# A change to a kernel

A Trainium2 kernel in raw Bass. Each change is traced through the code before it is run; then its result is given, and at the end why.

## The inputs

From the reference program:

~~~python
kernel_name = 'mk_macaron_d1_jaxref_r8_14dc1d'
~~~

The reference program's inputs, by name, type and shape:

~~~text
L0_attn_x: float32 [8, 256, 128]
L0_attn_WQ: float32 [128, 128]
L0_attn_bQ: float32 [128]
L0_attn_WK: float32 [128, 128]
L0_attn_bK: float32 [128]
L0_attn_WV: float32 [128, 128]
L0_attn_bV: float32 [128]
L0_attn_WO: float32 [8, 128]
L0_attn_bO: float32 [128]
L0_ffn_W_exp: float32 [128, 512]
L0_ffn_b_exp: float32 [512]
L0_ffn_up_weights: float32 [9, 256, 2, 2]
L0_ffn_up_bias: float32 [512]
L0_ffn_down_weights: float32 [9, 256, 2, 2]
L0_ffn_W_con: float32 [512, 128]
L0_ffn_b_con: float32 [128]
L0_ffn_down_bias: float32 [128]
~~~

## The kernel

This version passes the check below. Parts that the changes do not touch are left out, as marked.

~~~python
import concourse.bass as bass
from concourse import mybir
from contextlib import ExitStack
F32 = mybir.dt.float32
BF16 = mybir.dt.bfloat16
ALU = mybir.AluOpType
ACT = mybir.ActivationFunctionType
AX = mybir.AxisListType
B, S, D, H = 8, 256, 128, 16
DH = D // H
HID = 4 * D
C = HID // D
STAGES = HID.bit_length() - 1
EPS = 1e-5
SCALE = float(DH) ** -0.5
MASKED = -1e30
HH = H // 2
HP = HH // 2
J = S // 64
UNITS = 2 * B
PARTS = 3
ROWS = PARTS * PARTS * DH
VW = 32
MAX_AT = {3: 0, 0: 256, 2: 320}
EXP_AT = {3: 0, 0: 64, 1: 320}
def build(nc, x, WQ, bQ, WK, bK, WV, bV, WO, bO, W_exp, b_exp, up_w, up_b, down_w, W_con, b_con, down_b, out):
    ctx = ExitStack()
    with ctx:
        def sb(name, shape, dt=F32):
            return ctx.enter_context(nc.sbuf_tensor(name, shape, dt))
        def sem(name):
            return ctx.enter_context(nc.semaphore(name))
        X = sb("X", [128, B, 2, D])
        HT = sb("HT", [128, B, C, S])
        XNT = sb("XNT", [128, B, S])
        XN = sb("XN", [128, 2, 2, D])
        XN2T = sb("XN2T", [128, S])
        YS = sb("YS", [128, S])
        ST1 = sb("ST1", [128, 2 * B, 6])
        ST = sb("ST", [128, 2, 6])
        VE = sb("VE", [128, 2])
        MV1 = sb("MV1", [128, B, 2, 2])
        RS1 = sb("RS1", [128, B, 2])
        MV = sb("MV", [128, 2, 2])
        RS = sb("RS", [128, 2])
        POW = sb("POW", [128, B * 2])
        WUP = sb("WUP", [128, 2, HID])
        WDT = sb("WDT", [128, 2, HID])
        TM = sb("TM", [128, 2, HID])
        WDN = sb("WDN", [128, C, D])
        BW = sb("BW", [128, STAGES, 1024])
        PR = BW[:, :, :].rearrange("p s n -> p (s n)").bitcast(BF16)[:, 0:B * 2 * PARTS * S]\
# ... lines 53 to 56 left out
        WQP = sb("WQP", [128, D])
        WKP = sb("WKP", [128, D])
        WOs = sb("WOs", [DH + 1, D])
        BV = sb("BV", [128, D])
        BVP = sb("BVP", [128, D // 2])
        ROW = sb("ROW", [C, 2, D])
        RTM = sb("RTM", [C, 2, D])
        RW = sb("RW", [C, STAGES - 2, 256])
        RCOL = sb("RCOL", [8, D])
        COL = sb("COL", [128, 12])
        CW = sb("CW", [128, 2, 2, 4])
        CT = sb("CT", [128, 3, C])
        BUP = sb("BUP", [128, C])
        BQS = sb("BQS", [128, 1])
        BY = sb("BY", [128, 2])
        IDF = sb("IDF", [128, 128])
        IDB = sb("IDB", [128, 128], BF16)
        TRI = sb("TRI", [128, 2, 128])
        MSK = sb("MSK", [128, 2, 4, 64], BF16)
        QKF = sb("QKF", [128, 2, 2, S])
        RES = sb("RES", [128, 2, 2, S])
        QS = sb("QS", [128, 4, HH, S], BF16)
        KS = sb("KS", [128, 4, HH, S], BF16)
        VA = sb("VA", [128, B, 2 * D])
        OWN = sb("OWN", [128, 2])
        VS = sb("VS", [128, 2, H // 2, J, VW])
        PX = HT[:, 0:5, :, :].rearrange("p b c t -> p (b c t)")\
            .rearrange("p (g k n) -> p g k n", g=2, k=5)
        ONES = sb("ONES", [128, 2], BF16)
        PM = sb("PM", [128, 2, 5, 8])
        NM = sb("NM", [128, HP, J])
        NR = sb("NR", [128, HP * J])
        MP = sb("MP", [128, 8, HP * J], BF16)
        ZC = sb("ZC", [128, HP * J])
        EPSC = sb("EPSC", [128, 2])
        HOLD = sb("HOLD", [128, 1])
        HOLDP = sb("HOLDP", [128, 1])
        MT = sb("MT", [PARTS * HP * J, 128], BF16)
        OT = sb("OT", [128, S])
        RD = sb("RD", [128, 2 * HH])
        ZH = sb("ZH", [128, 2, DH, H])
        Z = sb("Z", [128, 2, DH])
        ZT = sb("ZT", [DH + 1, S])
        P = [ctx.enter_context(nc.psum_tensor(f"P{i}", [128, 512], F32)) for i in range(8)]
        scr_q = nc.dram_tensor("scr_q", [B, ROWS + PARTS, H, S], BF16).ap()
        scr_k = nc.dram_tensor("scr_k", [B, PARTS * DH, H, S], BF16).ap()
# ... lines 103 to 117 left out
        ve3_ready = sem("ve3_ready")
# ... lines 119 to 136 left out
        xn1_ready = sem("xn1_ready")
        t1_done = sem("t1_done")
        xnt1_ready = sem("xnt1_ready")
        up1_done = [sem(f"up1_done{c}") for c in range(C)]
        gelu1_done = [sem(f"gelu1_done{c}") for c in range(C)]
        down1_done = sem("down1_done")
        ys1_ready = sem("ys1_ready")
# ... lines 144 to 148 left out
        xn2_ready = sem("xn2_ready")
        t2_done = sem("t2_done")
        xn2t_ready = sem("xn2t_ready")
# ... lines 152 to 170 left out
        mt_done = sem("mt_done")
        mts_ready = sem("mts_ready")
        m_in = [sem(f"m_in{u}") for u in range(4)]
        s2_done = [sem(f"s2_done{k}") for k in range(5)]
        exp_done = [sem(f"exp_done{k}") for k in range(5)]
        pv_done = sem("pv_done")
        ot_ready = sem("ot_ready")
        ott_done = sem("ott_done")
        rd_ready = sem("rd_ready")
        zh_ready = sem("zh_ready")
# ... lines 181 to 184 left out
        x2_done = sem("x2_done")
        st3 = sem("st3")
        mv3_ready = sem("mv3_ready")
        rs3_ready = sem("rs3_ready")
        xn3_ready = sem("xn3_ready")
        t3_done = sem("t3_done")
        xnt3_ready = sem("xnt3_ready")
        up3_done = [sem(f"up3_done{c}") for c in range(C)]
        gelu3_done = [sem(f"gelu3_done{c}") for c in range(C)]
        down3_done = sem("down3_done")
        ys3_ready = sem("ys3_ready")
        yt3_done = sem("yt3_done")
        out_ready = sem("out_ready")
        out_sent = sem("out_sent")
        CONSTS = 6
        up_flat = up_w.rearrange("s k a c -> s (k a c)")
        down_flat = down_w.rearrange("s k a c -> s (k a c)")
        FIRST, LAST = -2, UNITS + 2
        LOOP_FROM, ROUNDS = 5, 2
        def steps(eng, step):
            for s in range(FIRST, LOOP_FROM):
                step(s, s, 0)
            with eng.Fori(0, ROUNDS) as it:
                for s in range(LOOP_FROM, LOOP_FROM + 4):
                    step(s, it * 4 + s, it)
            for s in range(LOOP_FROM + 4 * ROUNDS, LAST + 1):
                step(s, s, 0)
        def batches(eng, step):
            step(0, 0)
            step(1, 1)
            with eng.Fori(0, B // 2 - 2) as it:
                step(it * 2 + 2, 2)
                step(it * 2 + 3, 3)
            step(B - 2, B - 2)
            step(B - 1, B - 1)
        def one(b):
            return bass.ds(b, 1)
        def xb(b):
            return X[:, one(b), :, :].rearrange("p o u d -> p (o u) d")
        def part(b, i):
            return PR[:, one(b), :, i, :].rearrange("p o q t -> p (o q) t")
        def bank(g, k):
            return (5 * g + k) % 2
        def head(par, hp):
            return HP * par + hp
# ... lines 230 to 232 left out
            def load_x(n):
                half = slice(n * B // 2, (n + 1) * B // 2)
                sp.dma_start(X[:, half, :, :].rearrange("p b u d -> p (b u) d"),
                             x[half].rearrange("b (u p) d -> p (b u) d", p=128)).then_inc(x_in[n], 16)
# ... lines 237 to 255 left out
            def load_unit(u, b, half):
                heads = slice(half * HH, (half + 1) * HH)
                sp.dma_start(QS[0:ROWS + PARTS, u, :, :].rearrange("p h t -> p (h t)"),
                             scr_q[one(b), :, heads, :].rearrange("o r h t -> (o r) (h t)"))\
                  .then_inc(stack_in[u], 16)
                src = scr_k[one(b), :, heads, :].rearrange("o r h t -> o r (h t)")
                sp.dma_start(KS[0:ROWS, u, :, :].rearrange("p h t -> p (h t)"),
                             src.to_broadcast([PARTS, PARTS * DH, HH * S])).then_inc(stack_in[u], 16)
# ... lines 264 to 279 left out
            def step(s, t, it):
                g = s + 3
                if 4 <= g < UNITS:
                    sp.wait_ge(s2_done[4], t)
                    load_unit(g % 4, 2 * it + g // 2, g % 2)
                g = s + 1
                if 0 <= g < UNITS:
                    sp.wait_ge(mts_ready, t + 2)
                    for par in range(2):
                        sp.dma_start(QS[ROWS:ROWS + PARTS, g % 4, HP * par:HP * (par + 1), :]
                                     .rearrange("i h t -> i (h t)"),
                                     MT[:, 64 * par:64 * par + 64]).then_inc(m_in[g % 4], 16)
# ... lines 292 to 298 left out
        def _(pool):
            chain = [0]
            def link(ins):
                chain[0] += 1
                ins.then_inc(pool_chain, 1)
                pool.wait_ge(pool_chain, chain[0])
# ... lines 305 to 319 left out
            for s in range(STAGES - 2):
                w = 2 ** s
                y = ROW[:, s % 2, :].rearrange("p (n a w) -> p n a w", a=2, w=w)
                W = RW[:, s, :].rearrange("p (n w a c) -> p n w a c", w=w, a=2, c=2)
# ... lines 324 to 332 left out
            def rstd1(n):
                half = slice(n * B // 2, (n + 1) * B // 2)
                pool.wait_ge(ln1_stats, n + 1)
                link(pool.tensor_scalar(MV1[:, half, :, 1], MV1[:, half, :, 1], EPS, None, ALU.add))
                link(pool.tensor_tensor(RS1[:, half, :].rearrange("p b u -> p (b u)"),
                                        MV1[:, half, :, 1].rearrange("p b u -> p (b u)"), POW[:, 0:B], ALU.pow))
            def xn1(b, n):
                if n >= 2:
                    pool.wait_ge(t1_done, b - 1)
                xn = XN[:, n % 2, :, :]
                pool.tensor_tensor(xn, xb(b), MV1[:, one(b), :, 0:1].rearrange("p o u c -> p (o u) c")
                                   .to_broadcast([128, 2, D]), ALU.subtract).then_inc(xc1_ready, 1)
                pool.wait_ge(xc1_ready, b + 1)
                pool.tensor_tensor(xn, xn, RS1[:, one(b), :].rearrange("p o u -> p (o u)").unsqueeze(2)
                                   .to_broadcast([128, 2, D]), ALU.mult).then_inc(xn1_ready, 1)
# ... lines 348 to 383 left out
            def rstd2(b):
                pool.wait_ge(mv2_ready, b + 1)
                pool.tensor_tensor(VE[:, :], MV[:, :, 1], EPSC[:, :], ALU.add).then_inc(ve2_ready, 1)
                pool.wait_ge(ve2_ready, b + 1)
                pool.tensor_tensor(RS[:, :], VE[:, :], POW[:, 0:2], ALU.pow).then_inc(rs2_ready, 1)
            def half2(b, n):
                if n + 2 < B:
                    rstd2(b + 2)
                pool.wait_ge(part1_done, b + 1)
                if n >= 2:
                    pool.wait_ge(part3_done, b - 1)
                pool.tensor_tensor(RES[:, n % 2, :, :], QKF[:, n % 2, :, :], part(b, 0), ALU.subtract)\
                    .then_inc(res_ready, 1)
            rstd2(0)
            rstd2(1)
            batches(pool, half2)
            def step(s, t, it):
                b = s // 2
                if s % 2 == 0 and 0 <= b < B:
                    if b >= 2:
                        pool.wait_ge(pv_done, t - 2)
                    pool.tensor_tensor(HOLDP[:, :], ZC[:, 0:1], ZC[:, 0:1], ALU.add)
                    n = H // 2 * J
                    pool.tensor_tensor(VS[:, b % 2, :, :, :].rearrange("p a j (c w) -> p (a j) c w", c=2)[:, :, :, 0:DH],
                                       VA[:, one(2 * it + b), :].rearrange("p o (n d) -> p (o n) d", d=DH)
                                       .unsqueeze(2).to_broadcast([128, n, 2, DH]),
                                       OWN[:, :].unsqueeze(1).unsqueeze(3).to_broadcast([128, n, 2, DH]),
                                       ALU.mult).then_inc(vs_ready, 1)
                g = s + 2
                if 0 <= g < UNITS:
                    nm = NM[:, :, :].rearrange("p a j -> p (a j)")
                    pool.wait_ge(nm_ready, t + 3)
                    if g >= 1:
                        pool.wait_ge(mt_done, t + 2)
                    pool.tensor_tensor(MP[:, 0, :], nm, ZC[:, :], ALU.add).then_inc(mp1, 1)
                    pool.wait_ge(mp1, t + 3)
                    pool.tensor_tensor(NR[:, :], nm, MP[:, 0, :], ALU.subtract).then_inc(mp2, 1)
                    pool.wait_ge(mp2, t + 3)
                    pool.tensor_tensor(MP[:, 1, :], NR[:, :], ZC[:, :], ALU.add).then_inc(mp3, 1)
                    pool.wait_ge(mp3, t + 3)
                    pool.tensor_tensor(MP[:, 2, :], NR[:, :], MP[:, 1, :], ALU.subtract).then_inc(mp_ready, 1)
            pool.wait_ge(vb_ready, B)
            pool.wait_ge(own_ready, 2)
            steps(pool, step)
            with pool.Fori(0, B) as b:
                pool.wait_ge(mv3_ready, b + 1)
                pool.tensor_tensor(VE[:, :], MV[:, :, 1], EPSC[:, :], ALU.add).then_inc(ve3_ready, 1)
                pool.wait_ge(ve3_ready, b + 1)
                pool.tensor_tensor(RS[:, :], VE[:, :], POW[:, 0:2], ALU.pow).then_inc(rs3_ready, 1)
        @block.scalar
        def _(act):
            act.dma_start(ROW[:, 0, :], b_exp.rearrange("(c n) -> c n", c=C)).then_inc(row_in, 16)
            act.dma_start(RW[:, :, :], up_flat[0:STAGES - 2].rearrange("s (c n) -> c s n", c=C))\
                .then_inc(row_in, 16)
            act.dma_start(WDN[:, :, :], W_con.rearrange("(c p) e -> p c e", p=128)).then_inc(wcon_in, 16)
            act.dma_start(RCOL[0:C, :], up_b.rearrange("(c n) -> c n", c=C)).then_inc(rcol_in, 16)
            for n, v in ((4, bQ), (5, bK)):
                act.dma_start(RCOL[n:n + 1, :].rearrange("o (d h) -> o d h", h=H),
                              v.rearrange("(o h d) -> o d h", o=1, h=H),
                               allow_slow_non_contiguous=True).then_inc(rcol_in, 16)
            for n, v in ((6, b_con), (7, down_b)):
                act.dma_start(RCOL[n:n + 1, :], v.rearrange("(o n) -> o n", o=1)).then_inc(rcol_in, 16)
# ... lines 446 to 449 left out
            for dst, of in ((KS, ONES[:, :].bitcast(F32)), (QS, ZC[:, 0:1])):
                dst = dst[:, :, :, :].rearrange("p u h t -> p (u h t)").bitcast(F32)
                act.activation(dst, of.to_broadcast([128, 4 * HH * S // 2]), ACT.Copy).then_inc(fills, 1)
            act.wait_ge(wc_t, 1)
            act.activation(WDT[:, 0, :], P[7][:, :], ACT.Copy).then_inc(wdt_ready, 1)
            act.wait_ge(col_t, 1)
            act.activation(COL[:, 0:12], P[6][:, 0:12], ACT.Copy).then_inc(col_ready, 1)
            act.activation(IDB[:, :], IDF[:, :], ACT.Copy).then_inc(idb_ready, 1)
            act.wait_ge(tri_ready, 2)
            for par in range(2):
                rows = slice(64 * par, 64 * par + 64)
                for m in range(2):
                    act.activation(MSK[rows, m, :, :], TRI[rows, m, 64 * par:64 * par + 64].unsqueeze(1)
                                   .to_broadcast([64, 4, 64]), ACT.Copy).then_inc(msk_ready, 1)
            def gelu(b, c, up_done, gelu_done):
                act.wait_ge(up_done[c], b + 1)
                act.activation(HT[:, one(b), c, :].rearrange("p o t -> p (o t)"), P[1 + c][:, 0:S],
                               ACT.Gelu, bias=BUP[:, c:c + 1]).then_inc(gelu_done[c], 1)
            def xnt(b, t_done, ready):
                act.wait_ge(t_done, b + 1)
                act.activation(XNT[:, one(b), :].rearrange("p o t -> p (o t)"), P[0][:, 0:S], ACT.Copy)\
                   .then_inc(ready, 1)
            def ys(b, down_done, ready):
                act.wait_ge(down_done, b + 1)
                act.activation(YS[:, :], P[5][:, 0:S], ACT.Identity, bias=BY[:, 1:2], scale=0.5)\
                   .then_inc(ready, 1)
            xnt(0, t1_done, xnt1_ready)
            act.wait_ge(bias_ready, 3)
            xnt(1, t1_done, xnt1_ready)
            def gelus1(b, n):
                gelu(b, 0, up1_done, gelu1_done)
                gelu(b, 1, up1_done, gelu1_done)
                if n + 2 < B:
                    xnt(b + 2, t1_done, xnt1_ready)
                gelu(b, 2, up1_done, gelu1_done)
                gelu(b, 3, up1_done, gelu1_done)
            gelus1(0, 0)
            with act.Fori(1, B - 2) as b:
                gelus1(b, 1)
# ... lines 489 to 491 left out
            for dst, w in ((WQP, WQs), (WKP, WKs)):
                act.activation(dst[:, :].rearrange("k (d h) -> k d h", h=H),
                               w[:, :].rearrange("k (h d) -> k d h", h=H), ACT.Copy).then_inc(wqk_ready, 1)
            def ys1(b, first=False):
                if not first:
                    act.wait_ge(yt1_done, b)
                ys(b, down1_done, ys1_ready)
            def xn2t(b, first=False):
                if not first:
                    act.wait_ge(v_done, b)
                act.wait_ge(t2_done, b + 1)
                act.activation(XN2T[:, :], P[0][:, 0:S], ACT.Copy).then_inc(xn2t_ready, 1)
            def qk(b, n):
                if n >= 2:
                    act.wait_ge(res_ready, b - 1)
                if n == 0:
                    act.wait_ge(dn_stage, STAGES)
                act.wait_ge(qk_done, b + 1)
                for m, (bias, scale) in enumerate(((BQS[:, :], SCALE), (COL[:, 9:10], 1.0))):
                    for dst in (QKF[:, n % 2, m, :], part(b, 0)[:, m, :]):
                        ins = act.activation(dst, P[7][:, m * S:(m + 1) * S], ACT.Identity,
                                             bias=bias, scale=scale)
                ins.then_inc(part1_done, 1)
            def half2(b, n):
                xn2t(b, n == 0)
                if n + 2 < B:
                    ys1(b + 2)
                qk(b, n)
# ... lines 520 to 522 left out
            def exps(g, k, t):
                act.wait_ge(s2_done[k], t)
                act.activation(PX[:, g % 2, k, :], P[2 + bank(g, k)][:, :], ACT.Exp).then_inc(exp_done[k], 1)
            def step(s, t, it):
                def ex(k):
                    if 0 <= s < UNITS:
                        exps(s, k, t + 1)
                if 0 <= s < UNITS and s >= 2:
                    act.wait_ge(pv_done, t - 1)
                ex(0)
                g = s + 1
                if 0 <= g < UNITS:
                    act.wait_ge(mt_done, t + 2)
                    if g >= 1:
                        act.wait_ge(m_in[s % 4], (it + (s // 4 + 1)) * 32)
                    act.activation(MT[:, :], P[5][0:PARTS * HP * J, 0:64].bitcast(BF16), ACT.Copy)\
                       .then_inc(mts_ready, 1)
                ex(1)
                ex(2)
                ex(3)
                b = (s - 3) // 2
                if s % 2 and 0 <= b < B:
                    act.wait_ge(zt_done, 2 * it + (b + 1))
                    if b >= 1:
                        act.wait_ge(wo_done, 2 * it + b)
                    act.activation(ZT[0:DH, :], P[7][0:DH, 0:S], ACT.Copy).then_inc(zts_ready, 1)
                if 0 <= s - 1 < UNITS:
                    act.wait_ge(pv_done, t)
                    if s >= 2:
                        act.wait_ge(ott_done, t - 1)
                    act.activation(OT[:, :], P[4][:, 0:S], ACT.Copy).then_inc(ot_ready, 1)
                ex(4)
            steps(act, step)
            def ys3(b, first=False):
                if not first:
                    act.wait_ge(yt3_done, b)
                ys(b, down3_done, ys3_ready)
            def ffn2(b, n):
                gelu(b, 0, up3_done, gelu3_done)
                gelu(b, 1, up3_done, gelu3_done)
                if n + 2 < B:
                    xnt(b + 2, t3_done, xnt3_ready)
                gelu(b, 2, up3_done, gelu3_done)
                gelu(b, 3, up3_done, gelu3_done)
                if n >= 1:
                    ys3(b - 1, n == 1)
            xnt(0, t3_done, xnt3_ready)
            xnt(1, t3_done, xnt3_ready)
            batches(act, ffn2)
            ys3(B - 1)
        @block.vector
        def _(dve):
            chain = [0]
            def link(ins):
                chain[0] += 1
                ins.then_inc(dve_chain, 1)
                dve.wait_ge(dve_chain, chain[0])
            def stats1(half):
                dve.wait_ge(x_in[half], 16)
                tiles = range(half * B, half * B + B)
                for n in tiles:
                    ins = dve.bn_stats(ST1[:, n, :], X[:, n // 2, n % 2, :])
                link(ins)
                for n in tiles:
                    ins = dve.bn_aggr(MV1[:, n // 2, n % 2, :], ST1[:, n, :])
                ins.then_inc(ln1_stats, 1)
# ... lines 589 to 592 left out
            def stage(W, y, o, w, transposed, done):
                yv = y.rearrange("p (n a w) -> p n a w", a=2, w=w)
                Wv = W.rearrange("p (n w a c) -> p n w a c", w=w, a=2, c=2)
                for i in range(2):
                    wv = Wv[:, :, :, :, i].rearrange("p n w a -> p n a w") if not transposed else \
                        Wv[:, :, :, i, :].rearrange("p n w a -> p n a w")
                    ins = dve.tensor_tensor(TM[:, i, :].rearrange("p (n a w) -> p n a w", a=2, w=w), wv,
                                            yv[:, :, i:i + 1, :].to_broadcast([128, HID // (2 * w), 2, w]), ALU.mult)
                link(ins)
                ins = dve.tensor_tensor(o, TM[:, 0, :], TM[:, 1, :], ALU.add)
                done(ins)
# ... lines 604 to 606 left out
                def done(ins):
                    ins.then_inc(up_stage, 1)
                    dve.wait_ge(up_stage, s + 1)
# ... lines 610 to 614 left out
                def done(ins):
                    ins.then_inc(dn_stage, 1)
                    dve.wait_ge(dn_stage, n + 1)
# ... lines 618 to 621 left out
            def stats(b, st_done, mv_done):
                for u in range(2):
                    ins = dve.bn_stats(ST[:, u, :], X[:, one(b), u, :].rearrange("p o d -> p (o d)"))
                ins.then_inc(st_done, 1)
                dve.wait_ge(st_done, b + 1)
                dve.memset(HOLD[:, :], 0.0)
                for u in range(2):
                    ins = dve.bn_aggr(MV[:, u, :], ST[:, u, :])
                ins.then_inc(mv_done, 1)
            def normalise(b, n, rs_ready, left, ready):
                if n >= 2:
                    dve.wait_ge(left, b - 1)
                dve.wait_ge(rs_ready, b + 1)
                for u in range(2):
                    ins = dve.tensor_scalar(XN[:, n % 2, u, :], X[:, one(b), u, :].rearrange("p o d -> p (o d)"),
                                            MV[:, u, 0:1], RS[:, u:u + 1], ALU.subtract, ALU.mult)
                ins.then_inc(ready, 1)
            def x1_stats(b):
                dve.wait_ge(yt1_done, b + 1)
                dve.tensor_tensor(xb(b), xb(b), P[6][:, 0:S].rearrange("p (u d) -> p u d", u=2), ALU.add)\
                   .then_inc(x1_done, 1)
                dve.wait_ge(x1_done, b + 1)
                dve.memset(HOLD[:, :], 0.0)
                stats(b, st2, mv2_ready)
            def v_blocks(b):
                dve.wait_ge(v_done, b + 1)
                dve.tensor_tensor(VA[:, one(b), :].rearrange("p o (a j d) -> p (o a) j d", j=J, d=DH),
                                  P[1][:, 0:S].rearrange("p (j a d) -> p a j d", j=J, d=DH),
                                  BVP[:, :].rearrange("p (a d) -> p a d", d=DH).unsqueeze(2)
                                  .to_broadcast([128, H // 2, J, DH]), ALU.add).then_inc(vb_ready, 1)
            def parts(b, n):
                dve.wait_ge(res_ready, b + 1)
                dve.tensor_copy(part(b, 1), RES[:, n % 2, :, :]).then_inc(part2_done, 1)
                dve.wait_ge(part2_done, b + 1)
                dve.tensor_tensor(part(b, 2), RES[:, n % 2, :, :], part(b, 1), ALU.subtract)\
                   .then_inc(part3_done, 1)
# ... lines 658 to 663 left out
            def norm2(b, n):
                normalise(b, n, rs2_ready, t2_done, xn2_ready)
            def half2(b, n):
                v_blocks(b)
                if n + 2 < B:
                    x1_stats(b + 2)
                if n >= 1:
                    parts(b - 1, n - 1)
                if n + 2 < B:
                    norm2(b + 2, n + 2)
# ... lines 674 to 678 left out
            def maxima(g, k, t):
                dve.wait_ge(s1_done[k], t)
                dve.tensor_reduce(PM[:, g % 2, k, :], P[bank(g, k)][:, :].rearrange("p (n w) -> p n w", w=64),
                                  AX.X, ALU.max).then_inc(max_done[k], 1)
            def step(s, t, it):
                def mx(k):
                    if 0 <= s + 2 < UNITS:
                        maxima(s + 2, k, t + 3)
                mx(0)
                b = (s - 4) // 2
                if s % 2 == 0 and 0 <= b < B:
                    dve.wait_ge(wo_done, 2 * it + (b + 1))
                    x = xb(2 * it + b)
                    dve.tensor_tensor(x, x, P[7][:, S:2 * S].rearrange("p (u d) -> p u d", u=2), ALU.add)\
                       .then_inc(x2_done, 1)
                mx(1)
                mx(2)
                g = s - 2
                if 0 <= g < UNITS:
                    dve.wait_ge(ott_done, t - 1)
                    o = P[6][:, 0:2 * 128].rearrange("p (n w) -> p n w", w=VW // 2)
                    dve.reciprocal(RD[:, :], o[:, :, DH]).then_inc(rd_ready, 1)
                    dve.wait_ge(rd_ready, t - 1)
                    at = HH * (g % 2)
                    dve.tensor_tensor(ZH[:, :, :, at:at + HH].rearrange("p u d h -> p u h d"),
                                      P[6][:, 0:2 * 128].rearrange("p (u h w) -> p u h w", u=2, w=VW // 2)[:, :, :, 0:DH],
                                      RD[:, :].rearrange("p (u h) -> p u h", u=2).unsqueeze(3)
                                      .to_broadcast([128, 2, HH, DH]), ALU.mult).then_inc(zh_ready, 1)
                    if g % 2:
                        dve.wait_ge(zh_ready, t - 1)
                        if g >= 2:
                            dve.wait_ge(zt_done, 2 * it + g // 2)
                        dve.tensor_reduce(Z[:, :, :].rearrange("p u d -> p (u d)"),
                                          ZH[:, :, :, :].rearrange("p u d h -> p (u d) h"),
                                          AX.X, ALU.add).then_inc(z_ready, 1)
                mx(3)
                mx(4)
                g = s + 2
                if 0 <= g < UNITS:
                    if g >= 1:
                        dve.wait_ge(mp2, t + 2)
                    dve.wait_ge(max_done[4], t + 3)
                    pm = PM[:, g % 2, :, :]
                    for j, of in ((3, pm[:, 0:HP, 0:4]), (0, pm[:, 0:HP, 4:5]), (2, pm[:, 0:HP, 5:8]),
                                  (1, pm[:, HP, :].rearrange("p (a j) -> p a j", j=2))):
                        ins = dve.tensor_reduce(NM[:, :, j], of, AX.X, ALU.max, negate=True)
                    ins.then_inc(nm_ready, 1)
            steps(dve, step)
            dve.wait_ge(x2_done, B)
            def ln3(b, n):
                stats(b, st3, mv3_ready)
                normalise(b, n, rs3_ready, t3_done, xn3_ready)
            def result(b):
                dve.wait_ge(yt3_done, b + 1)
                dve.tensor_tensor(xb(b), xb(b), P[6][:, 0:S].rearrange("p (u d) -> p u d", u=2), ALU.add)\
                   .then_inc(out_ready, 1)
            def ffn2(b, n):
                if n + 2 < B:
                    ln3(b + 2, n + 2)
                if n >= 2:
                    result(b - 2)
            ln3(0, 0)
            ln3(1, 1)
            batches(dve, ffn2)
            result(B - 2)
            result(B - 1)
        @block.tensor
        def _(pe):
            pe.wait_ge(id_ready, 1)
# ... lines 748 to 752 left out
            pe.wait_ge(row_folded, 1)
            pe.transpose(P[6][:, 0:C], ROW[:, (STAGES - 2) % 2, :], IDF[0:C, 0:C])
            pe.transpose(P[6][:, C:C + 8], RCOL[:, :], IDF[0:8, 0:8]).then_inc(col_t, 1)
            def t_x(b, ready, left, done, first=False, slot=0):
                pe.wait_ge(ready, b + 1)
                if not first:
                    pe.wait_ge(left, b)
                for u in range(2):
                    ins = pe.transpose(P[0][:, u * 128:(u + 1) * 128], XN[:, slot, u, :], IDF[:, :])
                ins.then_inc(done, 1)
            def up(b, c, ready, gelu_done, done, first=False):
                if c == 0:
                    pe.wait_ge(ready, b + 1)
                if not first:
                    pe.wait_ge(gelu_done[c], b)
                pe.matmul(P[1 + c][:, 0:S], WUP[:, STAGES % 2, c * 128:(c + 1) * 128],
                          XNT[:, one(b), :].rearrange("p o t -> p (o t)"), start=True, stop=True)\
                  .then_inc(done[c], 1)
            def down(b, gelu_done, ys_ready, done, first=False):
                if not first:
                    pe.wait_ge(ys_ready, b)
                for c in range(C):
                    pe.wait_ge(gelu_done[c], b + 1)
                    ins = pe.matmul(P[5][:, 0:S], WDN[:, c, :],
                                    HT[:, one(b), c, :].rearrange("p o t -> p (o t)"),
                                    start=c == 0, stop=c == C - 1)
                ins.then_inc(done, 1)
            def t_y(b, ys_ready, left, done, first=False):
                pe.wait_ge(ys_ready, b + 1)
                if not first:
                    pe.wait_ge(left, b)
                for u in range(2):
                    ins = pe.transpose(P[6][:, u * 128:(u + 1) * 128], YS[:, u * 128:(u + 1) * 128], IDF[:, :])
                ins.then_inc(done, 1)
            def up1(b, c, first=False):
                up(b, c, xnt1_ready, gelu1_done, up1_done, first)
            def t_x1(b, n):
                t_x(b, xn1_ready, xnt1_ready, t1_done, n == 0, n % 2)
            def half1(b, n):
                up1(b, 0, n == 0)
                up1(b, 1, n == 0)
                if n + 2 < B:
                    t_x1(b + 2, n + 2)
                up1(b, 2, n == 0)
                up1(b, 3, n == 0)
            t_x1(0, 0)
            t_x1(1, 1)
            pe.wait_ge(up_stage, STAGES)
            batches(pe, half1)
            pe.wait_ge(dn_stage, STAGES)
            for c in range(C):
                ins = pe.transpose(P[7][:, c * 128:(c + 1) * 128],
                                   WDT[:, STAGES % 2, c * 128:(c + 1) * 128], IDF[:, :])
            ins.then_inc(wdn_t, 1)
            pe.wait_ge(wdn_ready, 1)
            def t_x2(b, n):
                t_x(b, xn2_ready, xn2t_ready, t2_done, n == 0, n % 2)
            def qkv(b, first=False):
                pe.wait_ge(xn2t_ready, b + 1)
                if not first:
                    pe.wait_ge(part1_done, b)
                for n, w in enumerate((WQP, WKP)):
                    ins = pe.matmul(P[7][:, n * S:(n + 1) * S], w[:, :], XN2T[:, :], start=True, stop=True)
                ins.then_inc(qk_done, 1)
                if not first:
                    pe.wait_ge(vb_ready, b)
                for j in range(J):
                    for par in range(2):
                        w = WVs[:, :].rearrange("k (f c n) -> k f c n", f=2, c=2)[:, :, par, :]
                        ins = pe.matmul(P[1][64 * par:64 * par + 64, 64 * j:64 * j + 64],
                                        XN2T[:, 64 * j:64 * j + 64], w, start=True, stop=True)
                ins.then_inc(v_done, 1)
            pe.wait_ge(wqk_ready, 2)
            def down1(b, first=False):
                down(b, gelu1_done, ys1_ready, down1_done, first)
            def t_y1(b, first=False):
                t_y(b, ys1_ready, x1_done, yt1_done, first)
            def half2(b, n):
                t_x2(b, n)
                if n + 2 < B:
                    down1(b + 2)
                qkv(b, n == 0)
                if n + 2 < B:
                    t_y1(b + 2)
# ... lines 837 to 845 left out
            def mask(ps, m, cols, first):
                n = cols // 64
                return pe.matmul(ps, IDB[:, :], MSK[:, m, 0:n, :], start=first, stop=False, skip_group_check=True)
# ... lines 849 to 895 left out
            def pv(g, t, it):
# ... lines 897 to 899 left out
                if g >= 1:
                    pe.wait_ge(ot_ready, t - 1)
                for i in range(J):
                    for hp in range(HP):
# ... lines 904 to 906 left out
                                        VS[:, g // 2 % 2, HP * (g % 2) + hp, i, :], px,
                                        start=i == 0, stop=i == J - 1)
                ins.then_inc(pv_done, 1)
            def step(s, t, it):
                def s1(k):
                    if 0 <= s + 2 < UNITS:
                        scores_max(s + 2, k, t + 3, it)
                def s2(k):
                    if 0 <= s < UNITS:
                        scores_exp(s, k, t + 1, it)
                s1(0)
                s2(0)
                s1(1)
                if 0 <= s + 1 < UNITS:
                    pe.wait_ge(mp_ready, t + 2)
                    if s + 1 >= 1:
                        pe.wait_ge(mts_ready, t + 1)
                    pe.transpose(P[5][:, 0:64].bitcast(BF16),
                                 MP[:, :, :].rearrange("p i n -> p (i n)"), IDB[:, :]).then_inc(mt_done, 1)
                s2(1)
                if 0 <= s - 2 < UNITS:
                    pe.wait_ge(ot_ready, t - 1)
                    if s - 2 >= 1:
                        pe.wait_ge(zh_ready, t - 2)
                    for u in range(2):
                        ins = pe.transpose(P[6][:, u * 128:(u + 1) * 128], OT[:, u * 128:(u + 1) * 128], IDF[:, :])
                    ins.then_inc(ott_done, 1)
                s1(2)
                s2(2)
                s1(3)
                s2(3)
                s1(4)
                b = (s - 3) // 2
                has_z = s % 2 and 0 <= b < B
                if has_z:
                    pe.wait_ge(z_ready, 2 * it + (b + 1))
                    for u in range(2):
                        ins = pe.transpose(P[7][0:DH, u * 128:(u + 1) * 128], Z[:, u, :], IDF[:, :])
                    ins.then_inc(zt_done, 1)
                if 0 <= s - 1 < UNITS:
                    pv(s - 1, t, it)
                s2(4)
                if has_z:
                    pe.wait_ge(zts_ready, 2 * it + (b + 1))
                    if b >= 1:
                        pe.wait_ge(x2_done, 2 * it + b)
                    for u in range(2):
                        ins = pe.matmul(P[7][:, S + u * 128:S + (u + 1) * 128], ZT[:, u * 128:(u + 1) * 128],
                                        WOs[:, :], start=True, stop=True)
                    ins.then_inc(wo_done, 1)
            steps(pe, step)
            def t_x3(b, n):
                t_x(b, xn3_ready, xnt3_ready, t3_done, n == 0, n % 2)
            def down3(b, first=False):
                down(b, gelu3_done, ys3_ready, down3_done, first)
            def t_y3(b, first=False):
                t_y(b, ys3_ready, out_ready, yt3_done, first)
            def ffn2(b, n):
                for c in range(C):
                    if c == 2 and n + 2 < B:
                        t_x3(b + 2, n + 2)
                    if c == 2 and n >= 2:
                        t_y3(b - 2, n == 2)
                    up(b, c, xnt3_ready, gelu3_done, up3_done, n == 0)
                if n >= 1:
                    down3(b - 1, n == 1)
            t_x3(0, 0)
            t_x3(1, 1)
            batches(pe, ffn2)
            t_y3(B - 2)
            down3(B - 1)
            t_y3(B - 1)
_INS = ["x", "WQ", "bQ", "WK", "bK", "WV", "bV", "WO", "bO"]
_FFN = ["W_exp", "b_exp", "up_weights", "up_bias", "down_weights", "W_con", "b_con", "down_bias"]
def kernel(**inputs):
# ... lines 982 to 987 left out
    for name in ["L0_attn_" + n for n in _INS] + ["L0_ffn_" + n for n in _FFN]:
        a = np.ascontiguousarray(inputs[name])
        arrays[name] = a
        args.append(nc.dram_tensor(name, a.shape, mb.dt.from_np(a.dtype), kind="ExternalInput").ap())
    out = nc.dram_tensor("out", (B, S, D), F32, kind="ExternalOutput").ap()
# ... lines 993 to 995 left out
~~~

## The check

Each version is built for the chip and then run in the instruction-level simulator with its race detector on. The run must end, and the outputs must be finite and agree with the reference within bounds. A version can fail by a data race, a semaphore race, a deadlock, NaN or inf, wrong values, a read of memory that it has not written, or a refusal by the build. The simulator fills memory that was never written with NaN and refuses most reads of bytes that still belong to an earlier tile. The race detector takes semaphore waits and drains, with what follows from them, as order. Queue order serves between TensorE's matmuls and transposes, except in the row-tile case below; on another engine it does not order a compute instruction's write after an earlier compute instruction's read, whatever the distance. It also counts as data races, when nothing orders them, two engines on one PSUM bank and 32-partition quadrant, reads included; two matmuls from different row tiles of one tiling mode into one bank and quadrant; and two Pool instructions in which different Q7 cores both read or both write the same 16 partitions, the cores being counted from each operand's start partition. A wait on an engine's compute instruction covers its earlier compute instructions. Most reads of SBUF or PSUM bytes last written under another tensor's name are refused, padding included.

## Change 1, to the kernel above

~~~diff
--- before.py
+++ after.py
@@ -397,8 +397,15 @@
             rstd2(0)
             rstd2(1)
             batches(pool, half2)
+            def rstd3(b):
+                pool.wait_ge(mv3_ready, b + 1)
+                pool.tensor_tensor(VE[:, :], MV[:, :, 1], EPSC[:, :], ALU.add).then_inc(ve3_ready, 1)
+                pool.wait_ge(ve3_ready, b + 1)
+                pool.tensor_tensor(RS[:, :], VE[:, :], POW[:, 0:2], ALU.pow).then_inc(rs3_ready, 1)
             def step(s, t, it):
                 b = s // 2
+                if s % 2 == 0 and s >= 4:
+                    rstd3(2 * it + (s - 4) // 2)
                 if s % 2 == 0 and 0 <= b < B:
                     if b >= 2:
                         pool.wait_ge(pv_done, t - 2)
@@ -425,11 +432,6 @@
             pool.wait_ge(vb_ready, B)
             pool.wait_ge(own_ready, 2)
             steps(pool, step)
-            with pool.Fori(0, B) as b:
-                pool.wait_ge(mv3_ready, b + 1)
-                pool.tensor_tensor(VE[:, :], MV[:, :, 1], EPSC[:, :], ALU.add).then_inc(ve3_ready, 1)
-                pool.wait_ge(ve3_ready, b + 1)
-                pool.tensor_tensor(RS[:, :], VE[:, :], POW[:, 0:2], ALU.pow).then_inc(rs3_ready, 1)
         @block.scalar
         def _(act):
             act.dma_start(ROW[:, 0, :], b_exp.rearrange("(c n) -> c n", c=C)).then_inc(row_in, 16)
@@ -461,28 +463,28 @@
                 for m in range(2):
                     act.activation(MSK[rows, m, :, :], TRI[rows, m, 64 * par:64 * par + 64].unsqueeze(1)
                                    .to_broadcast([64, 4, 64]), ACT.Copy).then_inc(msk_ready, 1)
-            def gelu(b, c, up_done, gelu_done):
+            def gelu(b, c, ps, up_done, gelu_done):
                 act.wait_ge(up_done[c], b + 1)
-                act.activation(HT[:, one(b), c, :].rearrange("p o t -> p (o t)"), P[1 + c][:, 0:S],
+                act.activation(HT[:, one(b), c, :].rearrange("p o t -> p (o t)"), ps[:, 0:S],
                                ACT.Gelu, bias=BUP[:, c:c + 1]).then_inc(gelu_done[c], 1)
-            def xnt(b, t_done, ready):
+            def xnt(b, ps, t_done, ready):
                 act.wait_ge(t_done, b + 1)
-                act.activation(XNT[:, one(b), :].rearrange("p o t -> p (o t)"), P[0][:, 0:S], ACT.Copy)\
+                act.activation(XNT[:, one(b), :].rearrange("p o t -> p (o t)"), ps[:, 0:S], ACT.Copy)\
                    .then_inc(ready, 1)
-            def ys(b, down_done, ready):
+            def ys(b, ps, down_done, ready):
                 act.wait_ge(down_done, b + 1)
-                act.activation(YS[:, :], P[5][:, 0:S], ACT.Identity, bias=BY[:, 1:2], scale=0.5)\
+                act.activation(YS[:, :], ps[:, 0:S], ACT.Identity, bias=BY[:, 1:2], scale=0.5)\
                    .then_inc(ready, 1)
-            xnt(0, t1_done, xnt1_ready)
+            xnt(0, P[0], t1_done, xnt1_ready)
             act.wait_ge(bias_ready, 3)
-            xnt(1, t1_done, xnt1_ready)
+            xnt(1, P[0], t1_done, xnt1_ready)
             def gelus1(b, n):
-                gelu(b, 0, up1_done, gelu1_done)
-                gelu(b, 1, up1_done, gelu1_done)
+                gelu(b, 0, P[1], up1_done, gelu1_done)
+                gelu(b, 1, P[2], up1_done, gelu1_done)
                 if n + 2 < B:
-                    xnt(b + 2, t1_done, xnt1_ready)
-                gelu(b, 2, up1_done, gelu1_done)
-                gelu(b, 3, up1_done, gelu1_done)
+                    xnt(b + 2, P[0], t1_done, xnt1_ready)
+                gelu(b, 2, P[3], up1_done, gelu1_done)
+                gelu(b, 3, P[4], up1_done, gelu1_done)
             gelus1(0, 0)
             with act.Fori(1, B - 2) as b:
                 gelus1(b, 1)
@@ -495,7 +497,7 @@
             def ys1(b, first=False):
                 if not first:
                     act.wait_ge(yt1_done, b)
-                ys(b, down1_done, ys1_ready)
+                ys(b, P[5], down1_done, ys1_ready)
             def xn2t(b, first=False):
                 if not first:
                     act.wait_ge(v_done, b)
@@ -523,6 +525,17 @@
             def exps(g, k, t):
                 act.wait_ge(s2_done[k], t)
                 act.activation(PX[:, g % 2, k, :], P[2 + bank(g, k)][:, :], ACT.Exp).then_inc(exp_done[k], 1)
+            def ffn2(b, n):
+                for c in range(C):
+                    gelu(b, c, P[c], up3_done, gelu3_done)
+                    if c == 1 and n >= 1:
+                        ys3(b - 1, n == 1)
+                if n == 2:
+                    xnt(B - 1, P[5][:, S:2 * S], t3_done, xnt3_ready)
+            def ys3(b, first=False):
+                if not first:
+                    act.wait_ge(yt3_done, b)
+                ys(b, P[4], down3_done, ys3_ready)
             def step(s, t, it):
                 def ex(k):
                     if 0 <= s < UNITS:
@@ -540,6 +553,9 @@
                 ex(1)
                 ex(2)
                 ex(3)
+                b = (s - 5) // 2
+                if s % 2 and b >= 0:
+                    xnt(2 * it + b, P[5][:, S:2 * S], t3_done, xnt3_ready)
                 b = (s - 3) // 2
                 if s % 2 and 0 <= b < B:
                     act.wait_ge(zt_done, 2 * it + (b + 1))
@@ -552,23 +568,12 @@
                         act.wait_ge(ott_done, t - 1)
                     act.activation(OT[:, :], P[4][:, 0:S], ACT.Copy).then_inc(ot_ready, 1)
                 ex(4)
+                if s >= UNITS:
+                    ffn2(s - UNITS, s - UNITS)
             steps(act, step)
-            def ys3(b, first=False):
-                if not first:
-                    act.wait_ge(yt3_done, b)
-                ys(b, down3_done, ys3_ready)
-            def ffn2(b, n):
-                gelu(b, 0, up3_done, gelu3_done)
-                gelu(b, 1, up3_done, gelu3_done)
-                if n + 2 < B:
-                    xnt(b + 2, t3_done, xnt3_ready)
-                gelu(b, 2, up3_done, gelu3_done)
-                gelu(b, 3, up3_done, gelu3_done)
-                if n >= 1:
-                    ys3(b - 1, n == 1)
-            xnt(0, t3_done, xnt3_ready)
-            xnt(1, t3_done, xnt3_ready)
-            batches(act, ffn2)
+            with act.Fori(3, B - 1) as b:
+                ffn2(b, 3)
+            ffn2(B - 1, B - 1)
             ys3(B - 1)
         @block.vector
         def _(dve):
@@ -680,6 +685,14 @@
                 dve.wait_ge(s1_done[k], t)
                 dve.tensor_reduce(PM[:, g % 2, k, :], P[bank(g, k)][:, :].rearrange("p (n w) -> p n w", w=64),
                                   AX.X, ALU.max).then_inc(max_done[k], 1)
+            def stats3(b):
+                dve.wait_ge(x2_done, b + 1)
+                dve.memset(HOLD[:, :], 0.0)
+                stats(b, st3, mv3_ready)
+            def result(b):
+                dve.wait_ge(yt3_done, b + 1)
+                dve.tensor_tensor(xb(b), xb(b), P[6][:, 0:S].rearrange("p (u d) -> p u d", u=2), ALU.add)\
+                   .then_inc(out_ready, 1)
             def step(s, t, it):
                 def mx(k):
                     if 0 <= s + 2 < UNITS:
@@ -691,7 +704,11 @@
                     x = xb(2 * it + b)
                     dve.tensor_tensor(x, x, P[7][:, S:2 * S].rearrange("p (u d) -> p u d", u=2), ALU.add)\
                        .then_inc(x2_done, 1)
+                    stats3(2 * it + b)
                 mx(1)
+                b = (s - 5) // 2
+                if s % 2 and b >= 0:
+                    normalise(2 * it + b, b % 2, rs3_ready, t3_done, xn3_ready)
                 mx(2)
                 g = s - 2
                 if 0 <= g < UNITS:
@@ -723,25 +740,12 @@
                                   (1, pm[:, HP, :].rearrange("p (a j) -> p a j", j=2))):
                         ins = dve.tensor_reduce(NM[:, :, j], of, AX.X, ALU.max, negate=True)
                     ins.then_inc(nm_ready, 1)
+                if s == UNITS + 2:
+                    normalise(B - 1, B - 1, rs3_ready, t3_done, xn3_ready)
+                    result(0)
             steps(dve, step)
-            dve.wait_ge(x2_done, B)
-            def ln3(b, n):
-                stats(b, st3, mv3_ready)
-                normalise(b, n, rs3_ready, t3_done, xn3_ready)
-            def result(b):
-                dve.wait_ge(yt3_done, b + 1)
-                dve.tensor_tensor(xb(b), xb(b), P[6][:, 0:S].rearrange("p (u d) -> p u d", u=2), ALU.add)\
-                   .then_inc(out_ready, 1)
-            def ffn2(b, n):
-                if n + 2 < B:
-                    ln3(b + 2, n + 2)
-                if n >= 2:
-                    result(b - 2)
-            ln3(0, 0)
-            ln3(1, 1)
-            batches(dve, ffn2)
-            result(B - 2)
-            result(B - 1)
+            with dve.Fori(1, B) as b:
+                result(b)
         @block.tensor
         def _(pe):
             pe.wait_ge(id_ready, 1)
@@ -753,27 +757,27 @@
             pe.wait_ge(row_folded, 1)
             pe.transpose(P[6][:, 0:C], ROW[:, (STAGES - 2) % 2, :], IDF[0:C, 0:C])
             pe.transpose(P[6][:, C:C + 8], RCOL[:, :], IDF[0:8, 0:8]).then_inc(col_t, 1)
-            def t_x(b, ready, left, done, first=False, slot=0):
+            def t_x(b, ps, ready, left, done, first, slot):
                 pe.wait_ge(ready, b + 1)
                 if not first:
                     pe.wait_ge(left, b)
                 for u in range(2):
-                    ins = pe.transpose(P[0][:, u * 128:(u + 1) * 128], XN[:, slot, u, :], IDF[:, :])
+                    ins = pe.transpose(ps[:, u * 128:(u + 1) * 128], XN[:, slot, u, :], IDF[:, :])
                 ins.then_inc(done, 1)
-            def up(b, c, ready, gelu_done, done, first=False):
+            def up(b, c, ps, ready, gelu_done, done, first=False):
                 if c == 0:
                     pe.wait_ge(ready, b + 1)
                 if not first:
                     pe.wait_ge(gelu_done[c], b)
-                pe.matmul(P[1 + c][:, 0:S], WUP[:, STAGES % 2, c * 128:(c + 1) * 128],
+                pe.matmul(ps[:, 0:S], WUP[:, STAGES % 2, c * 128:(c + 1) * 128],
                           XNT[:, one(b), :].rearrange("p o t -> p (o t)"), start=True, stop=True)\
                   .then_inc(done[c], 1)
-            def down(b, gelu_done, ys_ready, done, first=False):
+            def down(b, ps, gelu_done, ys_ready, done, first=False):
                 if not first:
                     pe.wait_ge(ys_ready, b)
                 for c in range(C):
                     pe.wait_ge(gelu_done[c], b + 1)
-                    ins = pe.matmul(P[5][:, 0:S], WDN[:, c, :],
+                    ins = pe.matmul(ps[:, 0:S], WDN[:, c, :],
                                     HT[:, one(b), c, :].rearrange("p o t -> p (o t)"),
                                     start=c == 0, stop=c == C - 1)
                 ins.then_inc(done, 1)
@@ -785,9 +789,9 @@
                     ins = pe.transpose(P[6][:, u * 128:(u + 1) * 128], YS[:, u * 128:(u + 1) * 128], IDF[:, :])
                 ins.then_inc(done, 1)
             def up1(b, c, first=False):
-                up(b, c, xnt1_ready, gelu1_done, up1_done, first)
+                up(b, c, P[1 + c], xnt1_ready, gelu1_done, up1_done, first)
             def t_x1(b, n):
-                t_x(b, xn1_ready, xnt1_ready, t1_done, n == 0, n % 2)
+                t_x(b, P[0], xn1_ready, xnt1_ready, t1_done, n == 0, n % 2)
             def half1(b, n):
                 up1(b, 0, n == 0)
                 up1(b, 1, n == 0)
@@ -806,7 +810,7 @@
             ins.then_inc(wdn_t, 1)
             pe.wait_ge(wdn_ready, 1)
             def t_x2(b, n):
-                t_x(b, xn2_ready, xn2t_ready, t2_done, n == 0, n % 2)
+                t_x(b, P[0], xn2_ready, xn2t_ready, t2_done, n == 0, n % 2)
             def qkv(b, first=False):
                 pe.wait_ge(xn2t_ready, b + 1)
                 if not first:
@@ -824,7 +828,7 @@
                 ins.then_inc(v_done, 1)
             pe.wait_ge(wqk_ready, 2)
             def down1(b, first=False):
-                down(b, gelu1_done, ys1_ready, down1_done, first)
+                down(b, P[5], gelu1_done, ys1_ready, down1_done, first)
             def t_y1(b, first=False):
                 t_y(b, ys1_ready, x1_done, yt1_done, first)
             def half2(b, n):
@@ -907,6 +911,22 @@
                                         VS[:, g // 2 % 2, HP * (g % 2) + hp, i, :], px,
                                         start=i == 0, stop=i == J - 1)
                 ins.then_inc(pv_done, 1)
+            def t_x3(b, n):
+                t_x(b, P[5][:, S:2 * S], xn3_ready, xnt3_ready, t3_done, n == 0, n % 2)
+            def down3(b, first=False):
+                down(b, P[4], gelu3_done, ys3_ready, down3_done, first)
+            def t_y3(b, first=False):
+                t_y(b, ys3_ready, out_ready, yt3_done, first)
+            def up3(b, n, chunks):
+                for c in chunks:
+                    up(b, c, P[c], xnt3_ready, gelu3_done, up3_done, n == 0)
+            def ffn2(b, n):
+                up3(b, n, range(0, 2))
+                if n >= 2:
+                    t_y3(b - 2, n == 2)
+                up3(b, n, range(2, 4))
+                if n >= 1:
+                    down3(b - 1, n == 1)
             def step(s, t, it):
                 def s1(k):
                     if 0 <= s + 2 < UNITS:
@@ -921,6 +941,9 @@
                     pe.wait_ge(mp_ready, t + 2)
                     if s + 1 >= 1:
                         pe.wait_ge(mts_ready, t + 1)
+                    b = (s - 6) // 2
+                    if s % 2 == 0 and b >= 0:
+                        pe.wait_ge(xnt3_ready, 2 * it + (b + 1))
                     pe.transpose(P[5][:, 0:64].bitcast(BF16),
                                  MP[:, :, :].rearrange("p i n -> p (i n)"), IDB[:, :]).then_inc(mt_done, 1)
                 s2(1)
@@ -936,6 +959,15 @@
                 s1(3)
                 s2(3)
                 s1(4)
+                b = (s - 5) // 2
+                if s % 2 and b >= 0:
+                    if s < UNITS - 1:
+                        pe.wait_ge(mts_ready, t + 2)
+                    t_x3(2 * it + b, b)
+                if s == UNITS:
+                    pe.wait_ge(exp_done[4], UNITS)
+                if UNITS <= s <= UNITS + 1:
+                    up3(s - UNITS, s - UNITS, range(0, 2))
                 b = (s - 3) // 2
                 has_z = s % 2 and 0 <= b < B
                 if has_z:
@@ -954,25 +986,19 @@
                         ins = pe.matmul(P[7][:, S + u * 128:S + (u + 1) * 128], ZT[:, u * 128:(u + 1) * 128],
                                         WOs[:, :], start=True, stop=True)
                     ins.then_inc(wo_done, 1)
+                if UNITS <= s <= UNITS + 1:
+                    up3(s - UNITS, s - UNITS, range(2, 4))
+                if s == UNITS + 1:
+                    pe.wait_ge(ot_ready, UNITS)
+                    down3(0, True)
+                if s == UNITS + 2:
+                    pe.wait_ge(zh_ready, UNITS)
+                    ffn2(2, 2)
+                    t_x3(B - 1, B - 1)
             steps(pe, step)
-            def t_x3(b, n):
-                t_x(b, xn3_ready, xnt3_ready, t3_done, n == 0, n % 2)
-            def down3(b, first=False):
-                down(b, gelu3_done, ys3_ready, down3_done, first)
-            def t_y3(b, first=False):
-                t_y(b, ys3_ready, out_ready, yt3_done, first)
-            def ffn2(b, n):
-                for c in range(C):
-                    if c == 2 and n + 2 < B:
-                        t_x3(b + 2, n + 2)
-                    if c == 2 and n >= 2:
-                        t_y3(b - 2, n == 2)
-                    up(b, c, xnt3_ready, gelu3_done, up3_done, n == 0)
-                if n >= 1:
-                    down3(b - 1, n == 1)
-            t_x3(0, 0)
-            t_x3(1, 1)
-            batches(pe, ffn2)
+            with pe.Fori(3, B - 1) as b:
+                ffn2(b, 3)
+            ffn2(B - 1, B - 1)
             t_y3(B - 2)
             down3(B - 1)
             t_y3(B - 1)
~~~

### Trace

1. The hunks in order.
- Pool: `rstd3(b)` (VE, RS, MV; mv3/ve3/rs3_ready) is called at even s >= 4, and the trailing Fori goes.
- ACT: `gelu`, `xnt`, `ys` take the PSUM tensor. xnt3 reads P[5][:, S:2*S] at odd s >= 5. `ffn2(s - UNITS)` runs at s = 16..18 with P[0..3] for gelu and P[4] for ys3, then Fori 3..6, then 7.
- DVE: `stats3` follows x2 (ST, MV, HOLD). `normalise` runs at odd s >= 5 (XN), and block 7 plus `result(0)` at s = 18. The wait on x2_done >= B goes.
- PE: helpers take the PSUM tensor. t_x3 writes P[5] upper half at odd s, the mt transpose gains an xnt3_ready wait, and up3, down3, t_y3 enter s = 16..18.

2. Block indices. `steps` gives s = -2..4, then s = 5..8 with it = 0, 1 (t = 5..12), then 13..18. Pool: s=4→0, 6→1, 8→2, t=10→3, t=12→4, 14→5, 16→6, 18→7. DVE stats3 is the same. normalise, t_x3 and xnt: 5→0, 7→1, 9→2, 11→3, 13→4, 15→5, 17→6. Block 7 comes at 18 on DVE and PE, and on ACT through `if n == 2: xnt(B - 1, ...)`. Every semaphore receives each block's increment once and in order.

3. Does `normalise(2 * it + b, b % 2, ...)` lose its XN guard? n is 0 or 1, so `dve.wait_ge(left, b - 1)` is never emitted there. Block 2 at t=9 overwrites slot 0, which t_x3(0) read at PE step 5. DVE's mx(0) at t=9 waits s1_done[0] >= 12, signalled by PE step 9, and that covers step 5. Block 4 at s=13 has mx(0) for unit 15. Block 5 at s=15 needs t_x3(3) of t=11, covered by the s=13 wait. Block 6 at s=17 needs t_x3(4) of s=13; the ott_done >= 14 wait at DVE s=15 is signalled by PE s=15. Block 7 passes n = 7 and waits t3_done >= 6. Slot reuse is ordered.

4. stats3(b+1) starts after its wait for x2_done >= b+2 on its own engine, which covers earlier bn_aggr reads of ST. Its wait for st_done >= b+2 comes before MV is written and covers normalise(b)'s reads. Pool's read of MV for b ended before rs3_ready b+1, which normalise(b) awaited. Pool's next RS write follows mv3_ready b+2, later than normalise(b). Pool's VE rewrite follows the same chain past the earlier pow. X is read after x2_done. These hold even for RAW on one engine, since rs3_ready carries mv3_ready.

5. P[5] is now shared by mt (columns 0:64) and t_x3 (columns 256:512), so PE writes and ACT reads must alternate at bank level.
- t=5: mt for unit 6, ACT copies MT (mts_ready 7), and t_x3(0) waits mts_ready >= 7. ACT reads xnt(0). At s=6, mt waits xnt3_ready >= 1.
- t=9: `first` is true because b=0 in the loop body, so t_x3(2) has no xnt3_ready wait. PE at t=8 already waited xnt3_ready >= 2.
- t=14: mt waits xnt3_ready >= 5.
- s=15: `if s < UNITS - 1` skips the mts wait. Could ACT still be reading unit 15's MT? PE at s=15 earlier waits ot_ready >= 14 before the OT transposes. ACT signals that in step 14 after the MT copy in that step. The read is complete.
- s=17 waits xnt3_ready >= 6; s=18 waits >= 7.
The mt transpose clears only bits of the bank, not data, as the Trainium skill's PSUM page says, and nothing accumulates there.

6. Deadlock in the loop. At even t, Pool waits mv3_ready before its MP and VS work. DVE stats3 needs only mx(0) and wo_done from PE step t-1. PE step t-1 needs mp_ready from Pool step t-2 and VS from step t-2 or before. At t=4: PE's mt for unit 5 uses Pool step 3, so PE can proceed. At odd t, normalise needs rs3_ready from Pool's start of step t-1. PE's t_x3 needs xn3_ready, which comes before mx(2). ACT's xnt follows ex(3), and PE issues s2(3) before t_x3. PE's mts wait needs ACT's MT copy, which needs ex(0), mt_done and m_in for unit s, all earlier. No cycle shows in the printed lines.

7. s = 16. PE waits exp_done[4] >= 16: ACT step 15's last exp, which needs only PE step 15. P[2], P[3] are free. P[0], P[1]: mp_ready 16, waited at s=14, implies nm_ready 16 and all maxima. ACT then writes HT[0], which overlays PX slot 0. Before it comes `act.wait_ge(pv_done, t)` with 16, so every pv read of PX has ended. HT[2..4] are later still.

8. s = 17. PE: OT transposes, t_x3(6), up3(1) on P[0], P[1] (gelu3_done >= 1), Z, WO, up3 on P[2], P[3], ot_ready >= 16, down3(0) into P[4]. The ot_ready wait ends ACT's OT read of P[4]. ACT: xnt(6), ZT copy, gelu(1,0), gelu(1,1), ys3(0) waiting down3_done >= 1. PE's down3(0) needs only gelus of block 0, WO needs zts_ready, already issued, and x2_done 7 from DVE step 16. No circle. DVE does normalise(6) before its ott_done 16 wait, so t_x3(6) is fed.

9. s = 18. PE waits zh_ready >= 16, so DVE is off P[6]; up3(2), t_y3(0) (ys3_ready >= 1), up3, down3(1) (ys3_ready >= 1), t_x3(7). DVE: x2 and stats3(7) after wo_done 8, normalise(7) after Pool's rs3_ready 8, result(0) after yt3_done 1. ACT: gelus 0 and 1, ys3(1) with yt3_done >= 1 and down3_done >= 2, gelus 2 and 3, xnt(7). PE's up3(2, chunk 2) needs gelu3_done[2] >= 2 from ACT step 17. All resolve.

10. Tail. b=3: t_y3(1) needs ys3_ready 2 and out_ready 1, both available; down3(2) needs ys3_ready 2. ACT ys3(2) needs yt3_done 2 and down3_done 3. Last: t_y3(5), down3(6), t_y3(6) after ys3_ready 7, down3(7), t_y3(7) after ys3_ready 8 and out_ready 7. ACT's final ys3(7) needs yt3_done 7. DVE's Fori 1..7 gives results 1..7. Counts close at 8.

11. Legality: PSUM operands are on ACT, DVE and PE only; Pool touches SBUF. Slicing an AP again (`ps[:, 0:S]` on P[5][:, S:2*S]) gives 256 fp32 columns inside the bank. New names `ys3` and `ffn2` are defined before steps runs. Scores_exp, scores_max and the remaining omitted lines cannot be checked, but steps 5 and 7 close from printed waits.

12. Nothing found fails. The riskiest new access is t_x3(5) in P[5] at s=15 without the mts wait; `pe.wait_ge(ot_ready, t - 1)` in the same step closes it. The forecast is a pass, with residual risk in the unseen lines.

Verdict before the run: it passes the check (chance of passing: 88 in 100).

### Result

The version passed the check.

## Why change 1 passed

A near version failed with a data race:

~~~text
PsumBankConflict: PSUM bank conflict (core 0): PE WRITE(P5) and the earlier Activation READ(P5) both use PSUM bank 5, partitions 0-31, and nothing orders them: the earlier instruction is Activation instruction #159 and engine PE is only synchronized with Activation instructions through #158.
Prior Instruction I-1157 : ACT Activation out=[dt.float32@XNT_set:R[Activation_tmp_1155][[2048, 128], [1, 256]]] in=[dt.float32@P5_set+256:[[512, 128], [1, 256]], 0, 1, 0] func=ActivationFunctionType.Copy  update:S[xnt3_ready]++1
[cut]
~~~

From that version to this one (the hunks that bear on the fault; 7 others are left out):

~~~diff
--- before.py
+++ after.py
@@ -557,6 +554,6 @@
                 ex(2)
                 ex(3)
-                b = (s - 6) // 2
-                if s % 2 == 0 and 0 <= b < B - 2:
+                b = (s - 5) // 2
+                if s % 2 and b >= 0:
                     xnt(2 * it + b, P[5][:, S:2 * S], t3_done, xnt3_ready)
                 b = (s - 3) // 2
@@ -950,4 +942,7 @@
                     if s + 1 >= 1:
                         pe.wait_ge(mts_ready, t + 1)
+                    b = (s - 6) // 2
+                    if s % 2 == 0 and b >= 0:
+                        pe.wait_ge(xnt3_ready, 2 * it + (b + 1))
                     pe.transpose(P[5][:, 0:64].bitcast(BF16),
                                  MP[:, :, :].rearrange("p i n -> p (i n)"), IDB[:, :]).then_inc(mt_done, 1)
@@ -965,6 +960,8 @@
                 s2(3)
                 s1(4)
-                b = (s - 6) // 2
-                if s % 2 == 0 and 0 <= b < B - 2:
+                b = (s - 5) // 2
+                if s % 2 and b >= 0:
+                    if s < UNITS - 1:
+                        pe.wait_ge(mts_ready, t + 2)
                     t_x3(2 * it + b, b)
                 if s == UNITS:
~~~

The easiest place to break was PSUM bank 5. The unit transpose writes `P[5][:, 0:64]`, `t_x3` writes `P[5][:, S:2 * S]`, and ACT reads both. Separate columns do not help: the stated check and the Trainium skill's PSUM page both count a bank and quadrant as one place.

At odd steps `pe.wait_ge(mts_ready, t + 2)` ends ACT's MT read before `t_x3`. At the next even step `pe.wait_ge(xnt3_ready, 2 * it + (b + 1))` ends the XNT read before the unit transpose: >= 1 at t=6, >= 2 at t=8, >= 3 at t=10, >= 4 at t=12, >= 5 at s=14. Step 15 skips the mts wait. There `pe.wait_ge(ot_ready, t - 1)`, with 14, covers ACT step 14, whose MT copy precedes its OT copy.

The near version ran `t_x3` and `xnt` at even steps. Just before the next unit transpose, the only printed wait on an ACT semaphore was the one on `mts_ready` (`mp_ready` is Pool's), and ACT signals that count before `xnt` in the same step. The message fits: the prior read is `P5_set+256`, updating `xnt3_ready`, instruction #159, while PE is synchronized through #158. The PE write is not named in the printed part; likely it is that unit transpose.

On a chip. No chip run of this version is shown, and a pass in the simulator leaves that open.

The trace in hindsight. The forecast was right. Step 5 decided it: it treated `P[5]` as one bank and followed each PE write back to the ACT read before it, the even-step `xnt3_ready` wait included. Step 12 ranks `t_x3(5)` at s=15 as riskiest, and its closing wait is correct, but the near run broke on a write after the XNT read, which step 5 had also closed. The pass settles the deadlock doubts of steps 6 and 8 to 10, and the hidden `scores_exp` and `scores_max` left open in step 11, for the simulator only.

To carry over. When a change puts a second producer and reader pair in other columns of a PSUM bank in use, check before each PE write a wait that covers the latest read of either part. A count signalled earlier in the same step of the reading engine does not cover a read issued after it.
